# A change to a kernel

A Trainium2 kernel in raw Bass. Each change is traced through the code before it is run; then its result is given, and at the end why.

## The kernel

This version passes the check below.

~~~python
from contextlib import ExitStack
import concourse.bass as bass
from concourse import mybir
F32 = mybir.dt.float32
BF16 = mybir.dt.bfloat16
I32 = mybir.dt.int32
ALU = mybir.AluOpType
ACT = mybir.ActivationFunctionType
AX_X = mybir.AxisListType.X
P = 128
G = 4
C = 10
LC = 2 * C
SHARED = 12
GROUPS = [(0, 4), (4, 4), (8, 2)]
EPS = 1e-5
def build(nc, x, src, dst, edge_attr, edge_w, edge_w2, W1, b1, W2, b2, Wq, Wk, Wv, out):
    N, F = x.shape
    E = edge_attr.shape[0]
    HID = W1.shape[1]
    HEADS, FH, _ = Wq.shape
    SB = E // P // G
    T = SB * G
    TF = E // P - T
    TL = T + TF
    TAIL = E - P * TL
    assert 0 < TF < G and 0 < TAIL < P
    CHUNKS = N // P // (2 * C) * 2
    COLS = CHUNKS * C
    REST = (N - P * COLS) // C
    assert REST * C == N - P * COLS and 0 < REST <= 32 and CHUNKS % 4 == 2
    SPARE = G * P
    CF = C * F
    LCHUNKS = CHUNKS // 2
    agg_src = nc.dram_tensor("agg_src", (N + SPARE, F), F32).ap()
    agg_dst = nc.dram_tensor("agg_dst", (N + SPARE, F), F32).ap()
    agg = [agg_src, agg_dst]
    x1 = nc.dram_tensor("x1", (N, F), F32).ap()
    acc = nc.dram_tensor("acc", (N + SPARE, F), F32).ap()
    def main_nodes(a):
        return a[0:P * COLS, :].rearrange("(p j) f -> p (j f)", p=P)
    def rest_nodes(a):
        return a[P * COLS:N, :].rearrange("(p j) f -> p (j f)", p=REST)
    def is_rest(q):
        return isinstance(q, int) and q == CHUNKS
    def rows(q):
        return REST if is_rest(q) else P
    def chunk_of(a, q):
        return rest_nodes(a) if is_rest(q) else main_nodes(a)[:, bass.ds(q * CF, CF)]
    def last_pass_chunk(a, q):
        return rest_nodes(a) if isinstance(q, int) and q == LCHUNKS else main_nodes(a)[:, bass.ds(q * LC * F, LC * F)]
    def size(pre, q):
        last, nodes = (CHUNKS, C) if pre == "a_" else (LCHUNKS, LC)
        return (REST, C) if isinstance(q, int) and q == last else (P, nodes)
    def is_tail(k):
        return isinstance(k, int) and k == SB
    def tiles(k):
        return TF + 1 if is_tail(k) else G
    def cols(table, k):
        return table[:, T:TL + 1] if is_tail(k) else table[:, bass.ds(k * G, G)]
    ZR = 2 * SHARED
    ZW = (N + SPARE) * F // P // ZR
    assert ZW * P * ZR == (N + SPARE) * F and ZW >= G * F and SHARED % 4 == 0
    with ExitStack() as ctx:
        def sb(name, shape, dt=F32):
            return ctx.enter_context(nc.sbuf_tensor(name, shape, dt))
        def sem(name):
            return ctx.enter_context(nc.semaphore(name))
        def slots_of(make, name, *args, slots=2):
            return [make(f"{name}{n}", *args) for n in range(slots)]
        def for_chains(make, name, *args, slots=2):
            return [slots_of(make, f"{name}{c}_", *args, slots=slots) for c in "sd"]
        zeros = sb("zeros", [P, ZW])
        ident = sb("ident", [P, P])
        earlier = sb("earlier", [P, G * P])
        w1 = sb("w1", [2 * F, HID])
        w2 = sb("w2", [HID, F])
        b1c = sb("b1c", [HID, 1])
        b2r = sb("b2r", [P, F])
        wqkv = sb("wqkv", [F, 3 * F])
        eps = sb("eps", [P, 1])
        idx_i = [sb("src_i", [P, TL + 1], I32), sb("dst_i", [P, TL + 1], I32)]
        idx_f = [sb("src_f", [P, TL + 1]), sb("dst_f", [P, TL + 1])]
        to_spare = [sb("src_spare", [P, TL + 1]), sb("dst_spare", [P, TL + 1])]
        spare_i = sb("spare_i", [P, G], I32)
        spare_f = sb("spare_f", [P, G])
        ew = sb("ew", [P, TL + 1])
        ew2 = sb("ew2", [P, TL + 1])
        weight = sb("weight", [P, TL + 1])
        attr = slots_of(sb, "attr", [P, G * F])
        col = for_chains(sb, "col", [P, G], slots=4)
        same = for_chains(sb, "same", [P, G * G * P], BF16)
        parts = slots_of(sb, "parts", [P, 3, G * F], BF16)
        left = slots_of(sb, "left", [P, G * F])
        rank = for_chains(sb, "rank", [P, G])
        move = for_chains(sb, "move", [P, G], slots=4)
        target = for_chains(sb, "target", [P, G], I32, slots=4)
        pay = for_chains(sb, "pay", [P, G * F], slots=4)
        gidx = slots_of(sb, "gidx", [P, G], I32, slots=4)
        xg = slots_of(sb, "xg", [P, G * F], slots=4)
        xgT = slots_of(sb, "xgT", [F, G * P])
        k_sb = slots_of(sb, "k_sb", [P, G * F])
        qk = slots_of(sb, "qk", [P, G * F])
        alpha = slots_of(sb, "alpha", [P, G * HEADS])
        alpha_w = slots_of(sb, "alpha_w", [P, G * HEADS])
        msg = slots_of(sb, "msg", [P, G * F])
        def views(tile, n):
            w = tile.shape[1] // n
            return [tile[:, k * w:(k + 1) * w] for k in range(n)]
        sums_in = sb("sums_in", [P, 8 * CF])
        x_and_sum = sb("x_and_sum", [P, 8 * CF])
        x_and_out = sb("x_and_out", [P, 8 * CF])
        as_in, ad_in = views(sums_in, 8)[0:4], views(sums_in, 8)[4:8]
        xa = views(x_and_sum, 4)
        x_in, xb = views(x_and_out, 8)[0:4], views(x_and_out, 8)[4:8]
        xaT = slots_of(sb, "xaT", [2 * F, 4 * P])
        hT = slots_of(sb, "hT", [HID, 4 * P])
        res = slots_of(sb, "res", [P, CF])
        dev = slots_of(sb, "dev", [P, CF], slots=4)
        sq = slots_of(sb, "sq", [P, LC * F])
        total = slots_of(sb, "total", [P, LC])
        sqsum = slots_of(sb, "sqsum", [P, LC])
        std = slots_of(sb, "std", [P, LC])
        folded = slots_of(sb, "folded", [P, LC * F // 2])
        rstd = slots_of(sb, "rstd", [P, LC], slots=4)
        y_out = slots_of(sb, "y_out", [P, CF], slots=4)
        last_in, last_out = views(sums_in, 4), views(x_and_out, 4)
        norm = {"a_": (dev, y_out), "f_": (views(x_and_sum, 4), last_out)}
        pairs = [ctx.enter_context(nc.psum_tensor(f"pair{b}", [P, 1024], F32)) for b in range(4)]
        banks = [pairs[b // 2][:, b % 2 * 512:b % 2 * 512 + 512] for b in range(8)]
        row_ps = [[banks[0], banks[1]], [banks[2], banks[3]]]
        sum_ps = [[banks[4], banks[5]], [banks[6], banks[7]]]
        QKV = 256
        qkv_ps = [pairs[1][:, 0:G * QKV].rearrange("p (g f) -> p g f", f=QKV),
                  pairs[3][:, 0:G * QKV].rearrange("p (g f) -> p g f", f=QKV)]
        xgT_ps = [pairs[1][0:F, 0:G * P], pairs[3][0:F, 0:G * P]]
        xaT_ps = banks[0:2]
        h_ps = banks[2:4]
        y_ps = [banks[4:6], banks[6:8]]
        HALF = C // 2
        S = {name: sem(name) for name in (
            "zero_made src_zeroed dst_zeroed dense_consts idx_loaded filled ident_made mask_made spare_made table_step tables_made "
            "wqkv_zero wqkv_loaded eps_made "
            "a_x_copied a_prepped a_turned a_turn_sb a_h a_h_sb a_y a_res a_sum a_dev a_sq a_sqsum a_std a_rstd a_out "
            "attr_high attr_left attr_mid attr_split msg_high msg_left msg_mid msg_split "
            "m_gidx m_turned m_turn_sb m_qkv m_k_sb m_qk m_alpha m_alpha_w m_msg "
            "f_fold f_sum f_dev f_sq f_sqsum f_std f_rstd f_out").split()}
        attr_in = slots_of(sem, "attr_in")
        a_in = slots_of(sem, "a_in", slots=4)
        a_stored = slots_of(sem, "a_stored", slots=4)
        m_got = slots_of(sem, "m_got")
        f_in = slots_of(sem, "f_in", slots=4)
        f_stored = slots_of(sem, "f_stored", slots=4)
        chain = [{n: sem(f"{n}_{c}") for n in
                  ("col", "row", "same", "moved", "target", "sum", "pay", "scatter", "landed")}
                 for c in ("s1", "d1", "s2")]
        block = ctx.enter_context(nc.Block())
        def at(i, off):
            return 4 * i + off, off % 2, 2 * i + off // 2
        last_of = {"a_": CHUNKS, "f_": LCHUNKS}
        def exists(step, last):
            return not isinstance(step, int) or 0 <= step <= last
        def reuse(eng, semaphore, count):
            if not isinstance(count, int) or count > 0:
                eng.wait_ge(semaphore, count)
        def v3(tile, n, inner=F):
            return tile.rearrange("p (c f) -> p c f", f=inner)
        @block.sync
        def _(sp):
            def clear(a, first, runs, zeroed):
                share = a.rearrange("n f -> (n f)").rearrange("(p r w) -> p r w", p=P, r=ZR)
                sp.dma_start(share[:, bass.ds(first, runs), :],
                             zeros[:, :].unsqueeze(1).to_broadcast([P, runs, ZW])).then_inc(zeroed, 16)
            sp.wait_ge(S["zero_made"], 1)
            clear(agg_src, 0, ZR // 2, S["src_zeroed"])
            for table, a in ((idx_i[0], src), (idx_i[1], dst), (ew, edge_w), (ew2, edge_w2)):
                for n, lo, hi in ((P, 0, T), (P, T, TL), (TAIL, TL, TL + 1)):
                    sp.dma_start(table[0:n, lo:hi], a[P * lo:P * lo + n * (hi - lo)].rearrange(
                        "(p t) -> p t", p=n)).then_inc(S["idx_loaded"], 16)
            attr_main = edge_attr[0:P * T, :].rearrange("(p t) f -> p (t f)", p=P)
            def load_attr(i, off):
                k, s, _ = at(i, off)
                reuse(sp, S["attr_split"], k - 1)
                if is_tail(k):
                    sp.dma_start(attr[s][:, 0:TF * F], edge_attr[P * T:P * TL, :].rearrange(
                        "(p t) f -> p (t f)", p=P)).then_inc(attr_in[s], 16)
                    sp.dma_start(attr[s][0:TAIL, TF * F:(TF + 1) * F], edge_attr[P * TL:E, :]).then_inc(attr_in[s], 16)
                else:
                    sp.dma_start(attr[s][:, :], attr_main[:, bass.ds(k * G * F, G * F)]).then_inc(attr_in[s], 16)
            load_attr(0, 0)
            load_attr(0, 1)
            clear(agg_src, ZR // 2, ZR - ZR // 2, S["src_zeroed"])
            sp.dma_start(acc[N:N + SPARE, :].rearrange("(p g) f -> p (g f)", p=P),
                         zeros[:, 0:G * F]).then_inc(S["dst_zeroed"], 16)
            sp.wait_ge(S["src_zeroed"], 32)
            def shared_step(i, off):
                k, s, _ = at(i, off)
                load_attr(i, off + 2)
                reuse(sp, chain[1]["scatter"], 16 * G * k)
                clear(agg_dst, 2 * k, 1, S["dst_zeroed"])
                sp.wait_ge(chain[0]["scatter"], 16 * G * k + 16 * G)
                clear(agg_dst, 2 * k + 1, 1, S["dst_zeroed"])
            for n in range(4):
                shared_step(0, n)
            with sp.Fori(1, SHARED // 4) as i:
                for n in range(4):
                    shared_step(i, n)
            with sp.Fori(SHARED // 4, SB // 4 - 1) as i:
                for n in range(4):
                    load_attr(i, n + 2)
            for k in range(SB // 4 * 4 - 2, SB + 1):
                load_attr(0, k)
            sp.wait_ge(chain[0]["scatter"], 16 * (TL + 1))
            sp.wait_ge(chain[1]["scatter"], 16 * (TL + 1))
            def load_nodes(i, off):
                q, s, _ = at(i, off)
                reuse(sp, S["a_x_copied"], q - 3)
                reuse(sp, S["a_prepped"], q - 3)
                for tile, a in ((x_in, x), (as_in, agg_src), (ad_in, agg_dst)):
                    sp.dma_start(tile[off % 4][0:rows(q), :], chunk_of(a, q)).then_inc(a_in[off % 4], 16)
            for n in range(8):
                load_nodes(0, n)
            with sp.Fori(2, CHUNKS // 4) as i:
                for n in range(4):
                    load_nodes(i, n)
            for q in range(CHUNKS // 4 * 4, CHUNKS + 1):
                load_nodes(0, q)
            sp.wait_ge(chain[2]["scatter"], 16 * (TL + 1))
            def load_acc(i, off):
                q, s, _ = at(i, off)
                reuse(sp, S["f_dev"], q - 3)
                reuse(sp, S["f_fold"], q - 3)
                n, c = size("f_", q)
                sp.dma_start(last_in[off % 4][0:n, 0:c * F], last_pass_chunk(acc, q)).then_inc(f_in[off % 4], 16)
            for n in range(8):
                load_acc(0, n)
            with sp.Fori(2, LCHUNKS // 4) as i:
                for n in range(4):
                    load_acc(i, n)
            for q in range(LCHUNKS // 4 * 4, LCHUNKS + 1):
                load_acc(0, q)
            for s in range(4):
                sp.wait_ge(f_stored[s], 16 * ((LCHUNKS - s) // 4 + 1))
        @block.gpsimd
        def _(pool):
            nc.gpsimd.memset(ident[:, :], 0.0).then_inc(S["filled"], 1)
            nc.gpsimd.memset(earlier[:, :], 1.0).then_inc(S["filled"], 1)
            pool.wait_ge(S["filled"], 2)
            nc.gpsimd.affine_select(out=ident[:, :], in_=ident[:, :], compare_op=ALU.not_equal, fill=1.0, base=0,
                                    pattern=[[-1, P]], channel_multiplier=1).then_inc(S["ident_made"], 1)
            own = earlier[:, (G - 1) * P:G * P]
            nc.gpsimd.affine_select(out=own, in_=own, compare_op=ALU.is_ge, fill=0.0, base=0,
                                    pattern=[[-1, P]], channel_multiplier=1).then_inc(S["mask_made"], 1)
            nc.gpsimd.iota(spare_i[:, :], pattern=[[P, G]], base=N, channel_multiplier=1).then_inc(S["spare_made"], 1)
            def scatter(ch, dest, c, i, off):
                k, s, _ = at(i, off)
                sm = chain[ch]
                pool.wait_ge(sm["pay"], k + 1)
                if not isinstance(k, int) or k > 0:
                    pool.wait_ge(sm["scatter"], 16 * G * k)
                    pool.sem_inc(sm["landed"], 1)
                for g in range(tiles(k)):
                    nc.gpsimd.indirect_dma_start(
                        dest[:, :], bass.IndirectOffsetOnAxis(ap=target[c][off % 4][:, g:g + 1], axis=0),
                        pay[c][off % 4][:, g * F:(g + 1) * F], None, compute_op=ALU.add).then_inc(sm["scatter"], 16)
            def sums_step(i, off):
                for c in (0, 1):
                    scatter(c, agg[c], c, i, off)
            def shared_step(i, off):
                k, s, _ = at(i, off)
                reuse(pool, chain[1]["scatter"], 16 * G * k)
                scatter(0, agg_src, 0, i, off)
                pool.wait_ge(chain[0]["scatter"], 16 * G * k + 16 * G)
                scatter(1, agg_src, 1, i, off)
            pool.wait_ge(S["src_zeroed"], 32)
            for n in range(4):
                shared_step(0, n)
            with pool.Fori(1, SHARED // 4) as i:
                for n in range(4):
                    shared_step(i, n)
            pool.wait_ge(chain[1]["scatter"], 16 * G * SHARED)
            pool.wait_ge(S["dst_zeroed"], 16 * (2 * SHARED + 1))
            with pool.Fori(SHARED // 4, SB // 4) as i:
                for n in range(4):
                    sums_step(i, n)
            for k in range(SB // 4 * 4, SB + 1):
                sums_step(0, k)
            def prep(i, off):
                q, s, m = at(i, off)
                n = rows(q)
                pool.wait_ge(a_in[off % 4], 48 * (i + off // 4 + 1))
                reuse(pool, S["a_turned"], 3 * (q - 3))
                nc.gpsimd.tensor_tensor(xa[off % 4][0:n, :].rearrange("p (c f) -> p c f", c=C)[:, :, F:2 * F],
                                        v3(as_in[off % 4][0:n, :], n), v3(ad_in[off % 4][0:n, :], n), ALU.add)
                reuse(pool, S["a_res"], q - 3)
                nc.gpsimd.tensor_tensor(v3(xb[off % 4][0:n, :], n), v3(x_in[off % 4][0:n, :], n),
                                        b2r[0:n, :].unsqueeze(1).to_broadcast([n, C, F]),
                                        ALU.add).then_inc(S["a_prepped"], 1)
            def scale(pre, stored, per_store, i, off):
                q, s, m = at(i, off)
                n, c = size(pre, q)
                dev, y = norm[pre]
                pool.wait_ge(S[pre + "rstd"], q + 1)
                reuse(pool, stored[off % 4], per_store * (i + off // 4))
                nc.gpsimd.tensor_tensor(v3(y[off % 4][0:n, 0:c * F], n), v3(dev[off % 4][0:n, 0:c * F], n),
                                        rstd[off % 4][0:n, 0:c].unsqueeze(2).to_broadcast([n, c, F]),
                                        ALU.mult).then_inc(S[pre + "out"], 1)
            def dense_step(i, off):
                if exists(at(i, off)[0], CHUNKS):
                    prep(i, off)
                if exists(at(i, off - 4)[0], CHUNKS):
                    scale("a_", a_stored, 32, i, off - 4)
            pool.wait_ge(S["dense_consts"], 64)
            for n in range(8):
                dense_step(0, n)
            with pool.Fori(2, CHUNKS // 4) as i:
                for n in range(4):
                    dense_step(i, n)
            for q in range(CHUNKS // 4 * 4, CHUNKS + 5):
                dense_step(0, q)
            def gather(i, off):
                k, s, m = at(i, off)
                for g in range(tiles(k)):
                    n = TAIL if is_tail(k) and g == TF else P
                    nc.gpsimd.indirect_dma_start(
                        xg[off % 4][0:n, g * F:(g + 1) * F], None, x1[:, :],
                        bass.IndirectOffsetOnAxis(ap=gidx[off % 4][0:n, g:g + 1], axis=0)).then_inc(m_got[s], 16)
            def attend_step(i, off):
                k = at(i, off)[0]
                if exists(k, SB):
                    pool.wait_ge(S["m_gidx"], k + 1)
                if exists(at(i, off - 4)[0], SB):
                    scatter(2, acc, 0, i, off - 4)
                if exists(k, SB):
                    gather(i, off)
            for s in range(4):
                pool.wait_ge(a_stored[s], 32 * ((CHUNKS - s) // 4 + 1))
            for n in range(4):
                attend_step(0, n)
            with pool.Fori(1, SB // 4) as i:
                for n in range(4):
                    attend_step(i, n)
            for k in range(SB // 4 * 4, SB + 5):
                attend_step(0, k)
            def fold(i, off):
                q, s, _ = at(i, off)
                if not exists(q, LCHUNKS):
                    return
                n, c = size("f_", q)
                pool.wait_ge(f_in[off % 4], 16 * (i + off // 4 + 1))
                reuse(pool, S["f_sum"], q - 1)
                x3 = v3(last_in[off % 4][0:n, 0:c * F], n)
                nc.gpsimd.tensor_tensor(v3(folded[s][0:n, 0:c * F // 2], n, F // 2), x3[:, :, 0:F // 2], x3[:, :, F // 2:F],
                                        ALU.add).then_inc(S["f_fold"], 1)
            def last_step(i, off):
                fold(i, off + 1)
                if exists(at(i, off - 2)[0], LCHUNKS):
                    scale("f_", f_stored, 16, i, off - 2)
            fold(0, 0)
            for n in range(8):
                last_step(0, n)
            with pool.Fori(2, LCHUNKS // 4) as i:
                for n in range(4):
                    last_step(i, n)
            for q in range(LCHUNKS // 4 * 4, LCHUNKS + 3):
                last_step(0, q)
        @block.scalar
        def _(act):
            act.dma_start(w1[:, :], W1).then_inc(S["dense_consts"], 16)
            act.dma_start(w2[:, :], W2).then_inc(S["dense_consts"], 16)
            act.dma_start(b1c[:, :], b1.rearrange("(h o) -> h o", o=1)).then_inc(S["dense_consts"], 16)
            act.dma_start(b2r[:, :], b2.rearrange("(o f) -> o f", o=1).to_broadcast([P, F])).then_inc(S["dense_consts"], 16)
            act.wait_ge(S["wqkv_zero"], 1)
            for n, w in enumerate((Wq, Wk, Wv)):
                for h in range(HEADS):
                    act.dma_start(wqkv[h * FH:(h + 1) * FH, n * F + h * FH:n * F + (h + 1) * FH],
                                 w[h]).then_inc(S["wqkv_loaded"], 16)
            def stage_col(ch, c, i, off):
                k, s, _ = at(i, off)
                reuse(act, chain[ch]["target"], k - 3)
                nc.scalar.copy(col[c][off % 4][:, 0:tiles(k)], cols(idx_f[c], k)).then_inc(chain[ch]["col"], 1)
            def copy_pay(ch, c, i, off):
                k, s, _ = at(i, off)
                act.wait_ge(chain[ch]["sum"], k + 1)
                act.wait_ge(chain[ch]["target"], k + 1)
                reuse(act, chain[ch]["landed"], k - 3)
                w = tiles(k) * F
                nc.scalar.copy(pay[c][off % 4][:, 0:w], sum_ps[c][s][:, 0:w]).then_inc(chain[ch]["pay"], 1)
            def sums_step(i, off):
                for c in (0, 1):
                    if exists(at(i, off)[0], SB):
                        stage_col(c, c, i, off)
                for c in (0, 1):
                    if exists(at(i, off - 1)[0], SB):
                        copy_pay(c, c, i, off - 1)
            act.wait_ge(S["tables_made"], 1)
            for n in range(4):
                sums_step(0, n)
            with act.Fori(1, SB // 4) as i:
                for n in range(4):
                    sums_step(i, n)
            for k in range(SB // 4 * 4, SB + 2):
                sums_step(0, k)
            def copy_turned(i, n3):
                q, g, u = 4 * i + n3 // 3, n3 % 3, n3 % 2
                w = GROUPS[g][1] * rows(q)
                act.wait_ge(S["a_turned"], 3 * q + g + 1)
                reuse(act, S["a_h"], 3 * q + g - 1)
                nc.scalar.copy(xaT[u][:, 0:w], xaT_ps[u][:, 0:w]).then_inc(S["a_turn_sb"], 1)
            def relu(i, n3):
                q, g, u = 4 * i + n3 // 3, n3 % 3, n3 % 2
                if not exists(q, CHUNKS):
                    return
                w = GROUPS[g][1] * rows(q)
                act.wait_ge(S["a_h"], 3 * q + g + 1)
                reuse(act, S["a_y"], 3 * q + g - 1)
                nc.scalar.activation(hT[u][:, 0:w], h_ps[u][:, 0:w], ACT.Relu,
                                     bias=b1c[:, 0:1]).then_inc(S["a_h_sb"], 1)
            def square(pre, i, off):
                q, s, _ = at(i, off)
                if not exists(q, last_of[pre]):
                    return
                n, c = size(pre, q)
                act.wait_ge(S[pre + "dev"], q + 1)
                reuse(act, S[pre + "sqsum"], q - 1)
                nc.scalar.activation(sq[s][0:n, 0:c * F], norm[pre][0][off % 4][0:n, 0:c * F],
                                     ACT.Square).then_inc(S[pre + "sq"], 1)
            def root(pre, i, off):
                q, s, _ = at(i, off)
                if not exists(q, last_of[pre]):
                    return
                n, c = size(pre, q)
                act.wait_ge(S[pre + "sqsum"], q + 1)
                reuse(act, S[pre + "rstd"], q - 1)
                nc.scalar.activation(std[s][0:n, 0:c], sqsum[s][0:n, 0:c], ACT.Sqrt, scale=1.0 / F,
                                     bias=eps[0:n, 0:1]).then_inc(S[pre + "std"], 1)
            def store(pre, dests, stored, i, off):
                q, s, _ = at(i, off)
                if not exists(q, last_of[pre]):
                    return
                act.wait_ge(S[pre + "out"], q + 1)
                n, c = size(pre, q)
                for dest in dests:
                    act.dma_start(chunk_of(dest, q) if pre == "a_" else last_pass_chunk(dest, q),
                                  norm[pre][1][off % 4][0:n, 0:c * F]).then_inc(stored[off % 4], 16)
            def dense_step(i, off):
                here = exists(at(i, off)[0], CHUNKS)
                for g in range(3):
                    if here:
                        copy_turned(i, 3 * off + g)
                    relu(i, 3 * off + g - 1)
                    if g == 0:
                        square("a_", i, off - 2)
                root("a_", i, off - 2)
                store("a_", (x1, acc), a_stored, i, off - 3)
            act.wait_ge(S["dense_consts"], 64)
            act.wait_ge(S["eps_made"], 1)
            for n in range(8):
                dense_step(0, n)
            with act.Fori(2, CHUNKS // 4) as i:
                for n in range(4):
                    dense_step(i, n)
            for q in range(CHUNKS // 4 * 4, CHUNKS + 4):
                dense_step(0, q)
            def stage_gather(i, off):
                k, s, m = at(i, off)
                reuse(act, m_got[s], 16 * G * m)
                reuse(act, S["m_turned"], k - 3)
                nc.scalar.copy(gidx[off % 4][:, 0:tiles(k)], cols(idx_f[1], k)).then_inc(S["m_gidx"], 1)
            def copy_turned_edges(i, off):
                k, s, _ = at(i, off)
                w = tiles(k)
                act.wait_ge(S["m_turned"], k + 1)
                reuse(act, S["m_qkv"], k - 1)
                nc.scalar.copy(xgT[s][:, 0:w * P], xgT_ps[s][:, 0:w * P]).then_inc(S["m_turn_sb"], 1)
            def copy_k(i, off):
                k, s, _ = at(i, off)
                w = tiles(k)
                act.wait_ge(S["m_qkv"], k + 1)
                reuse(act, S["m_qk"], k - 1)
                nc.scalar.copy(v3(k_sb[s][:, 0:w * F], P), qkv_ps[s][:, 0:w, F:2 * F]).then_inc(S["m_k_sb"], 1)
            def attend_step(i, off):
                if exists(at(i, off)[0], SB):
                    stage_col(2, 0, i, off)
                if exists(at(i, off + 2)[0], SB):
                    stage_gather(i, off + 2)
                if exists(at(i, off)[0], SB):
                    copy_turned_edges(i, off)
                if exists(at(i, off - 1)[0], SB):
                    copy_pay(2, 0, i, off - 1)
                if exists(at(i, off)[0], SB):
                    copy_k(i, off)
            stage_gather(0, 0)
            stage_gather(0, 1)
            for n in range(4):
                attend_step(0, n)
            with act.Fori(1, SB // 4 - 1) as i:
                for n in range(4):
                    attend_step(i, n)
            for k in range(SB // 4 * 4 - 4, SB + 2):
                attend_step(0, k)
            def last_step(i, off):
                square("f_", i, off)
                root("f_", i, off - 1)
                store("f_", (out,), f_stored, i, off - 3)
            for n in range(8):
                last_step(0, n)
            with act.Fori(2, LCHUNKS // 4) as i:
                for n in range(4):
                    last_step(i, n)
            for q in range(LCHUNKS // 4 * 4, LCHUNKS + 4):
                last_step(0, q)
        @block.tensor
        def _(pe):
            def turn_cols(ch, c, i, off):
                k, s, _ = at(i, off)
                pe.wait_ge(chain[ch]["col"], k + 1)
                reuse(pe, chain[ch]["same"], k - 1)
                for g in range(tiles(k)):
                    last = nc.tensor.transpose(row_ps[c][s][:, g * P:(g + 1) * P],
                                               col[c][off % 4][:, g:g + 1].to_broadcast([P, P]), ident[:, :])
                last.then_inc(chain[ch]["row"], 1)
            def sum_same(ch, c, i, off):
                k, s, _ = at(i, off)
                pe.wait_ge(chain[ch]["same"], k + 1)
                reuse(pe, chain[ch]["pay"], k - 1)
                for a in range(tiles(k)):
                    for b in range(a, tiles(k)):
                        at_b = b * G * P + a * P
                        for part in range(3):
                            last = nc.tensor.matmul(sum_ps[c][s][:, a * F:(a + 1) * F],
                                                    same[c][s][:, at_b:at_b + P],
                                                    parts[s][:, part, b * F:(b + 1) * F],
                                                    start=(b == a and part == 0),
                                                    stop=(b == tiles(k) - 1 and part == 2))
                last.then_inc(chain[ch]["sum"], 1)
            def sums_step(i, off):
                for c in (0, 1):
                    if exists(at(i, off)[0], SB):
                        turn_cols(c, c, i, off)
                if exists(at(i, off - 1)[0], SB):
                    pe.wait_ge(S["attr_split"], at(i, off - 1)[0] + 1)
                    for c in (0, 1):
                        sum_same(c, c, i, off - 1)
            pe.wait_ge(S["ident_made"], 1)
            for n in range(4):
                sums_step(0, n)
            with pe.Fori(1, SB // 4) as i:
                for n in range(4):
                    sums_step(i, n)
            for k in range(SB // 4 * 4, SB + 2):
                sums_step(0, k)
            def turn_nodes(i, n3):
                q, g, u = 4 * i + n3 // 3, n3 % 3, n3 % 2
                if not exists(q, CHUNKS):
                    return
                s, n = (n3 // 3) % 2, rows(q)
                if g == 0:
                    pe.wait_ge(S["a_x_copied"], q + 1)
                    pe.wait_ge(S["a_prepped"], q + 1)
                reuse(pe, S["a_turn_sb"], 3 * q + g - 1)
                c0, nc_ = GROUPS[g]
                for c in range(nc_):
                    last = nc.tensor.transpose(xaT_ps[u][:, c * n:(c + 1) * n],
                                               xa[n3 // 3 % 4][0:n, (c0 + c) * 2 * F:(c0 + c + 1) * 2 * F], ident[0:n, 0:n])
                last.then_inc(S["a_turned"], 1)
            def hidden(i, n3):
                q, g, u = 4 * i + n3 // 3, n3 % 3, n3 % 2
                if not exists(q, CHUNKS):
                    return
                w = GROUPS[g][1] * rows(q)
                pe.wait_ge(S["a_turn_sb"], 3 * q + g + 1)
                reuse(pe, S["a_h_sb"], 3 * q + g - 1)
                nc.tensor.matmul(h_ps[u][:, 0:w], w1[:, :], xaT[u][:, 0:w], start=True,
                                 stop=True).then_inc(S["a_h"], 1)
            def project(i, n3):
                q, g, u = 4 * i + n3 // 3, n3 % 3, n3 % 2
                if not exists(q, CHUNKS):
                    return
                s, n = (n3 // 3) % 2, rows(q)
                pe.wait_ge(S["a_h_sb"], 3 * q + g + 1)
                if g == 0:
                    reuse(pe, S["a_res"], q - 1)
                c0, nc_ = GROUPS[g]
                for c in range(nc_):
                    half, at_c = (c0 + c) // HALF, (c0 + c) % HALF * F
                    last = nc.tensor.matmul(y_ps[s][half][0:n, at_c:at_c + F], hT[u][:, c * n:(c + 1) * n],
                                            w2[:, :], start=True, stop=True)
                last.then_inc(S["a_y"], 1)
            def dense_step(i, off):
                for g in range(3):
                    turn_nodes(i, 3 * off + g)
                    hidden(i, 3 * off + g - 1)
                    project(i, 3 * off + g - 2)
            pe.wait_ge(S["dense_consts"], 64)
            for n in range(8):
                dense_step(0, n)
            with pe.Fori(2, CHUNKS // 4) as i:
                for n in range(4):
                    dense_step(i, n)
            for q in range(CHUNKS // 4 * 4, CHUNKS + 2):
                dense_step(0, q)
            def turn_edges(i, off):
                k, s, m = at(i, off)
                for g in range(tiles(k)):
                    last = nc.tensor.transpose(xgT_ps[s][:, g * P:(g + 1) * P], xg[off % 4][:, g * F:(g + 1) * F],
                                               ident[:, :])
                last.then_inc(S["m_turned"], 1)
            def project_edges(i, off):
                k, s, m = at(i, off)
                pe.wait_ge(S["m_turn_sb"], k + 1)
                for g in range(tiles(k)):
                    last = nc.tensor.matmul(qkv_ps[s][:, g, 0:3 * F], xgT[s][:, g * P:(g + 1) * P], wqkv[:, :],
                                            start=True, stop=True)
                last.then_inc(S["m_qkv"], 1)
            def attend_step(i, off):
                k, s, m = at(i, off)
                if exists(k, SB):
                    pe.wait_ge(m_got[s], 16 * G * m + 16 * tiles(k))
                    reuse(pe, S["m_msg"], k - 1)
                    turn_cols(2, 0, i, off)
                    turn_edges(i, off)
                if exists(at(i, off - 1)[0], SB):
                    pe.wait_ge(S["msg_split"], at(i, off - 1)[0] + 1)
                    sum_same(2, 0, i, off - 1)
                if exists(k, SB):
                    project_edges(i, off)
            pe.wait_ge(S["wqkv_loaded"], 16 * 3 * HEADS)
            for n in range(4):
                attend_step(0, n)
            with pe.Fori(1, SB // 4) as i:
                for n in range(4):
                    attend_step(i, n)
            for k in range(SB // 4 * 4, SB + 2):
                attend_step(0, k)
        @block.vector
        def _(dve):
            nc.vector.memset(zeros[:, :], 0.0).then_inc(S["zero_made"], 1)
            nc.vector.memset(wqkv[:, :], 0.0).then_inc(S["wqkv_zero"], 1)
            nc.vector.memset(eps[:, :], EPS).then_inc(S["eps_made"], 1)
            nc.vector.memset(weight[:, TL:TL + 1], 0.0)
            dve.wait_ge(S["spare_made"], 1)
            nc.vector.tensor_copy(spare_f[:, :], spare_i[:, :]).then_inc(S["table_step"], 1)
            dve.wait_ge(S["table_step"], 1)
            dve.wait_ge(S["idx_loaded"], 16 * 12)
            for c in (0, 1):
                nc.vector.tensor_copy(idx_f[c][:, 0:TL], idx_i[c][:, 0:TL])
                nc.vector.tensor_copy(idx_f[c][:, TL:TL + 1], spare_f[:, TF:TF + 1]).then_inc(S["table_step"], 1)
            dve.wait_ge(S["table_step"], 3)
            for c in (0, 1):
                nc.vector.tensor_copy(idx_f[c][0:TAIL, TL:TL + 1],
                                      idx_i[c][0:TAIL, TL:TL + 1]).then_inc(S["table_step"], 1)
            for n, lo, hi in ((P, 0, TL), (TAIL, TL, TL + 1)):
                nc.vector.scalar_tensor_tensor(out=weight[0:n, lo:hi], in0=ew[0:n, lo:hi], scalar=float(FH) ** -0.5,
                                               in1=ew2[0:n, lo:hi], op0=ALU.mult, op1=ALU.mult)
            dve.wait_ge(S["table_step"], 5)
            for c in (0, 1):
                nc.vector.tensor_tensor(to_spare[c][:, 0:T].rearrange("p (k g) -> p k g", g=G),
                                        spare_f[:, :].unsqueeze(1).to_broadcast([P, SB, G]),
                                        idx_f[c][:, 0:T].rearrange("p (k g) -> p k g", g=G), ALU.subtract)
                last = nc.vector.tensor_tensor(to_spare[c][:, T:TL + 1], spare_f[:, 0:TF + 1],
                                               idx_f[c][:, T:TL + 1], ALU.subtract)
            last.then_inc(S["tables_made"], 1)
            dve.wait_ge(S["tables_made"], 1)
            dve.wait_ge(S["mask_made"], 1)
            def compare(ch, c, i, off):
                k, s, _ = at(i, off)
                sm, t = chain[ch], tiles(k)
                dve.wait_ge(sm["row"], k + 1)
                reuse(dve, sm["sum"], k - 1)
                for b in range(t):
                    w = (b + 1) * P
                    last = nc.vector.scalar_tensor_tensor(
                        out=same[c][s][:, b * G * P:b * G * P + w], in0=row_ps[c][s][:, 0:w],
                        scalar=col[c][off % 4][:, b:b + 1], in1=earlier[:, G * P - w:G * P],
                        op0=ALU.is_equal, op1=ALU.mult, accum_out=rank[c][s][:, b:b + 1])
                last.then_inc(sm["same"], 1)
                dve.wait_ge(sm["same"], k + 1)
                nc.vector.scalar_tensor_tensor(out=move[c][off % 4][:, 0:t], in0=rank[c][s][:, 0:t], scalar=1.5,
                                               in1=cols(to_spare[c], k), op0=ALU.is_gt,
                                               op1=ALU.mult).then_inc(sm["moved"], 1)
                dve.wait_ge(sm["moved"], k + 1)
                reuse(dve, sm["landed"], k - 3)
                nc.vector.tensor_tensor(target[c][off % 4][:, 0:t], move[c][off % 4][:, 0:t], col[c][off % 4][:, 0:t],
                                        ALU.add).then_inc(sm["target"], 1)
            def split(name, value, i, off):
                k, s, _ = at(i, off)
                w = tiles(k) * F
                high, mid, low = (parts[s][:, part, 0:w] for part in range(3))
                nc.vector.tensor_copy(high, value[s][:, 0:w]).then_inc(S[name + "_high"], 1)
                dve.wait_ge(S[name + "_high"], k + 1)
                nc.vector.tensor_tensor(left[s][:, 0:w], value[s][:, 0:w], high, ALU.subtract).then_inc(S[name + "_left"], 1)
                dve.wait_ge(S[name + "_left"], k + 1)
                nc.vector.tensor_copy(mid, left[s][:, 0:w]).then_inc(S[name + "_mid"], 1)
                dve.wait_ge(S[name + "_mid"], k + 1)
                nc.vector.tensor_tensor(low, left[s][:, 0:w], mid, ALU.subtract).then_inc(S[name + "_split"], 1)
            def sums_step(i, off):
                k, s, m = at(i, off)
                dve.wait_ge(attr_in[s], 16 * (m + 1) + 16 * is_tail(k))
                for c in (0, 1):
                    reuse(dve, chain[c]["sum"], k - 1)
                split("attr", attr, i, off)
                for c in (0, 1):
                    compare(c, c, i, off)
            for n in range(4):
                sums_step(0, n)
            with dve.Fori(1, SB // 4) as i:
                for n in range(4):
                    sums_step(i, n)
            for k in range(SB // 4 * 4, SB + 1):
                sums_step(0, k)
            def deviate(pre, value, summed, width, i, off):
                q, s, _ = at(i, off)
                n, c = size(pre, q)
                nc.vector.tensor_reduce(total[s][0:n, 0:c], v3(summed[0:n, 0:c * width], n, width), AX_X,
                                        ALU.add).then_inc(S[pre + "sum"], 1)
                dve.wait_ge(S[pre + "sum"], q + 1)
                reuse(dve, S[pre + "out"], q - 3)
                nc.vector.scalar_tensor_tensor(out=v3(norm[pre][0][off % 4][0:n, 0:c * F], n),
                                               in0=total[s][0:n, 0:c].unsqueeze(2).to_broadcast([n, c, F]),
                                               scalar=-1.0 / F, in1=v3(value[0:n, 0:c * F], n), op0=ALU.mult,
                                               op1=ALU.add).then_inc(S[pre + "dev"], 1)
            def sum_squares(pre, i, off):
                q, s, _ = at(i, off)
                if not exists(q, last_of[pre]):
                    return
                n, c = size(pre, q)
                dve.wait_ge(S[pre + "sq"], q + 1)
                nc.vector.tensor_reduce(sqsum[s][0:n, 0:c], v3(sq[s][0:n, 0:c * F], n), AX_X,
                                        ALU.add).then_inc(S[pre + "sqsum"], 1)
            def invert(pre, i, off):
                q, s, _ = at(i, off)
                if not exists(q, last_of[pre]):
                    return
                n, c = size(pre, q)
                dve.wait_ge(S[pre + "std"], q + 1)
                reuse(dve, S[pre + "out"], q - 3)
                nc.vector.reciprocal(rstd[off % 4][0:n, 0:c], std[s][0:n, 0:c]).then_inc(S[pre + "rstd"], 1)
            def copy_x(i, off):
                q, s, m = at(i, off)
                n = rows(q)
                dve.wait_ge(a_in[off % 4], 48 * (i + off // 4 + 1))
                reuse(dve, S["a_turned"], 3 * (q - 3))
                nc.vector.tensor_copy(xa[off % 4][0:n, :].rearrange("p (c f) -> p c f", c=C)[:, :, 0:F],
                               v3(x_in[off % 4][0:n, :], n)).then_inc(S["a_x_copied"], 1)
            def dense_step(i, off):
                if exists(at(i, off + 2)[0], CHUNKS):
                    copy_x(i, off + 2)
                sum_squares("a_", i, off - 1)
                q, s, _ = at(i, off)
                if exists(q, CHUNKS):
                    n = rows(q)
                    dve.wait_ge(S["a_prepped"], q + 1)
                    dve.wait_ge(S["a_y"], 3 * q + 3)
                    for half in (0, 1):
                        lo = half * HALF * F
                        last = nc.vector.tensor_tensor(res[s][0:n, lo:lo + HALF * F], y_ps[s][half][0:n, 0:HALF * F],
                                                       xb[off % 4][0:n, lo:lo + HALF * F], ALU.add)
                    last.then_inc(S["a_res"], 1)
                    dve.wait_ge(S["a_res"], q + 1)
                    deviate("a_", res[s], res[s], F, i, off)
                invert("a_", i, off - 1)
            copy_x(0, 0)
            copy_x(0, 1)
            for n in range(8):
                dense_step(0, n)
            with dve.Fori(2, CHUNKS // 4) as i:
                for n in range(4):
                    dense_step(i, n)
            for q in range(CHUNKS // 4 * 4, CHUNKS + 2):
                dense_step(0, q)
            def message(i, off):
                k, s, _ = at(i, off)
                t = tiles(k)
                dve.wait_ge(S["m_k_sb"], k + 1)
                nc.vector.tensor_tensor(v3(qk[s][:, 0:t * F], P),
                                        qkv_ps[s][:, 0:t, 0:F],
                                        v3(k_sb[s][:, 0:t * F], P), ALU.mult).then_inc(S["m_qk"], 1)
                dve.wait_ge(S["m_qk"], k + 1)
                nc.vector.tensor_reduce(alpha[s][:, 0:t * HEADS],
                                        qk[s][:, 0:t * F].rearrange("p (h f) -> p h f", f=FH), AX_X,
                                        ALU.add).then_inc(S["m_alpha"], 1)
                dve.wait_ge(S["m_alpha"], k + 1)
                nc.vector.tensor_tensor(alpha_w[s][:, 0:t * HEADS].rearrange("p (g h) -> p g h", h=HEADS),
                                        alpha[s][:, 0:t * HEADS].rearrange("p (g h) -> p g h", h=HEADS),
                                        cols(weight, k).unsqueeze(2).to_broadcast([P, t, HEADS]),
                                        ALU.mult).then_inc(S["m_alpha_w"], 1)
                dve.wait_ge(S["m_alpha_w"], k + 1)
                nc.vector.tensor_tensor(msg[s][:, 0:t * F].rearrange("p (g h f) -> p g h f", g=t, f=FH),
                                        qkv_ps[s][:, 0:t, 2 * F:3 * F].rearrange("p g (h f) -> p g h f", f=FH),
                                        alpha_w[s][:, 0:t * HEADS].rearrange("p (g h) -> p g h", h=HEADS)
                                        .unsqueeze(3).to_broadcast([P, t, HEADS, FH]),
                                        ALU.mult).then_inc(S["m_msg"], 1)
            def attend_step(i, off):
                compare(2, 0, i, off)
                message(i, off)
                dve.wait_ge(S["m_msg"], at(i, off)[0] + 1)
                split("msg", msg, i, off)
            for n in range(4):
                attend_step(0, n)
            with dve.Fori(1, SB // 4) as i:
                for n in range(4):
                    attend_step(i, n)
            for k in range(SB // 4 * 4, SB + 1):
                attend_step(0, k)
            def last_step(i, off):
                q, s, m = at(i, off)
                if exists(q, LCHUNKS):
                    dve.wait_ge(f_in[off % 4], 16 * (i + off // 4 + 1))
                    dve.wait_ge(S["f_fold"], q + 1)
                    deviate("f_", last_in[off % 4], folded[s], F // 2, i, off)
                sum_squares("f_", i, off - 1)
                invert("f_", i, off - 2)
            for n in range(8):
                last_step(0, n)
            with dve.Fori(2, LCHUNKS // 4) as i:
                for n in range(4):
                    last_step(i, n)
            for q in range(LCHUNKS // 4 * 4, LCHUNKS + 3):
                last_step(0, q)
_INS = ["x", "src", "dst", "edge_attr_64", "edge_weight", "edge_weight_n2", "L0_gnn_W1", "L0_gnn_b1", "L0_gnn_W2",
        "L0_gnn_b2", "L1_gnn_Wq", "L1_gnn_Wk", "L1_gnn_Wv"]
def kernel(**inputs):
    import numpy as _np
    import concourse.bacc as _bacc
    from concourse import mybir as _mybir
    from concourse.bass_utils import run_bass_kernel_spmd as _run
    nc = _bacc.Bacc("TRN2", target_bir_lowering=False, num_devices=1)
    arrays, args = {}, []
    for name in _INS:
        a = _np.ascontiguousarray(inputs[name])
        arrays[f"in_{name}"] = a
        args.append(nc.dram_tensor(f"in_{name}", a.shape, _mybir.dt.from_np(a.dtype), kind="ExternalInput").ap())
    out = nc.dram_tensor("out_0", inputs["x"].shape, _mybir.dt.float32, kind="ExternalOutput").ap()
    build(nc, *args, out)
    r = _run(nc, [arrays], core_ids=[0])
    return r.results[0]["out_0"]
~~~

## The check

Each version is built for the chip and then run in the instruction-level simulator with its race detector on. The run must end, and the outputs must be finite and agree with the reference within bounds. A version can fail by a data race, a semaphore race, a deadlock, NaN or inf, wrong values, a read of memory that it has not written, or a refusal by the build. The simulator fills memory that was never written with NaN and refuses most reads of bytes that still belong to an earlier tile.

## Change 1, to the kernel above

~~~diff
--- before.py
+++ after.py
@@ -11,7 +11,7 @@
 G = 4
 C = 10
 LC = 2 * C
-SHARED = 12
+SHARED = 8
 GROUPS = [(0, 4), (4, 4), (8, 2)]
 EPS = 1e-5
 def build(nc, x, src, dst, edge_attr, edge_w, edge_w2, W1, b1, W2, b2, Wq, Wk, Wv, out):
@@ -196,9 +196,9 @@
             def shared_step(i, off):
                 k, s, _ = at(i, off)
                 load_attr(i, off + 2)
-                reuse(sp, chain[1]["scatter"], 16 * G * k)
+                reuse(sp, chain[1]["scatter"], 16 * G * k - 32)
                 clear(agg_dst, 2 * k, 1, S["dst_zeroed"])
-                sp.wait_ge(chain[0]["scatter"], 16 * G * k + 16 * G)
+                sp.wait_ge(chain[0]["scatter"], 16 * G * k + 16 * G - 32)
                 clear(agg_dst, 2 * k + 1, 1, S["dst_zeroed"])
             for n in range(4):
                 shared_step(0, n)
~~~

### Trace

1. The diff, hunk by hunk.
   - `SHARED = 12` becomes 8. This touches `ZR`, `ZW`, the size of `zeros`, all `clear` shapes, and the trip counts in the sync and gpsimd blocks.
   - `reuse(sp, chain[1]["scatter"], 16 * G * k - 32)` lowers a sync wait on `scatter_d1`, before `clear(agg_dst, 2 * k, ...)`.
   - `sp.wait_ge(chain[0]["scatter"], 16 * G * k + 16 * G - 32)` lowers a sync wait on `scatter_s1`, before `clear(agg_dst, 2 * k + 1, ...)`.

2. Constants. `ZR = 2 * SHARED` goes from 24 to 16. Does `assert ZW * P * ZR == (N + SPARE) * F` still hold? N is not printed. The asserts need N//2560 odd, N mod 2560 at most 320, and, with F = 64, N+512 a multiple of 48. N = 100000 fits: CHUNKS = 78, REST = 16, 100512/48 = 2094. There the new `ZW` is 100512/32 = 3141, and 3141·128·16 = 6432768 = 100512·64. For that N it holds, and `SHARED % 4 == 0` holds. N itself stays an inference.

3. Space. `zeros` grows from 2094·4 = 8376 B to 12564 B, by 4188 B per partition. With F = 64 and HID at most 128, the other fixed tensors come to about 162632 B: `same` 16384, `pay` 8192, the three dense buffers 61440, `dev`, `sq` and `y_out` 30720, `res` and `folded` 10240, and the rest smaller. Nine tables add 36·(TL+1) B. With E = 100000, TL = 781 gives 28152 B, so the total is 203348 B against about 212992 B. E is not printed; a TL of roughly 1050 to 1165 would fit before and not after. This leaves a small risk of refusal, not a finding.

4. Coverage of the clears. `agg_src` gets runs 0–7 and 8–15, since `ZR // 2` is 8. `agg_dst` gets runs 2k and 2k+1 for k = 0..7, so 0..15, all of it. `dst_zeroed` receives 16 clears plus the `acc` spare store: 17·16 = 272. Pool waits `16 * (2 * SHARED + 1)` = 272. These agree.

5. Trip counts. Both sides run k = 0..3 unrolled and `Fori(1, 2)` for 4..7. Pool then waits `scatter_d1` at 512 and continues from i = 2; sync continues `load_attr` from i = 2. The attribute loads stay one continuous sequence. `scatter_d1` at 512 equals 8 steps of four DMAs. This closes.

6. Do earlier clears touch memory in use? During shared steps both chains scatter to `agg_src`: `scatter(0, agg_src, 0, i, off)` and `scatter(1, agg_src, 1, i, off)`. Clears write only `agg_dst`. The first scatter there follows pool's wait for 272. There is no data race from the earlier pacing, and the line `pool.wait_ge(S["dst_zeroed"], ...)` closes it.

7. The lowered waits, first trip, k = 0. The first is `reuse` with −32, an integer not above zero, so it emits nothing. The second waits `scatter_s1` at 32. Pool issues four indirect DMAs in the `for g in range(tiles(k))` loop, each `.then_inc(sm["scatter"], 16)`, with no wait between them. Which increments bring the value to 32? The Trainium skill, on DMA, says SWDGE spreads a +1 over 16 engines, that nothing orders DMAs across engines, and that with several in flight on one semaphore an intermediate value does not tell which landed. DMAs 0 and 1, or 2 and 3, or pieces of all four can supply 32. Before, the wait was 64, the whole batch, met only by all four.

8. Middle trip, k = 5: sync waits `scatter_d1` at 288. Steps 0..4 total 320. Pool's `pool.wait_ge(sm["scatter"], 16 * G * k)` makes 256 settled before step 4's four DMAs start, so 288 lies in the midst of that batch. The `scatter_s1` wait is 352, between 320 and 384. At k = 7 they are 416 (384 to 448) and 480 (448 to 512). Every one lands mid-batch.

9. Could the queue order rescue it? All four come from gpsimd, but the Trainium skill's DMA page denies completion order for DMAs on one queue. Could sync always arrive late, with the batch complete? Nothing makes it: sync has only a load and a clear to issue, and pool may be waiting on `pay`. The increments stay unordered with the wait. A deadlock does not arise, since each threshold is lower than one that was already reachable.

10. Other counted waits sit at batch ends: `idx_loaded` at 192, `src_zeroed` at 32, `m_got` at a full step. The new ones are the exception. Values should stay right, because the waits only pace. The likely first failure is the semaphore race at the `scatter_s1` wait for 32. A space refusal is a lesser possibility.

Verdict before the run: it fails with a semaphore race (chance of passing: 13 in 100).

### Result

The version failed with a semaphore race.

~~~text
SemaphoreRace: SP (I-75) waits for semaphore $181 scatter_s1 >= 32, which can be met by Pool (I-395) (incremented it to 16), Pool (I-398) (incremented it to 32) and also by Pool (I-401) (incremented it to 48), Pool (I-404) (incremented it to 64): on hardware the wait may pass after either.
~~~

## Trying a fix

Step 7 found this: SP's wait for `scatter_s1` >= 32 can be met by any part of Pool's first batch, I-395 to I-404. Step 8 shows the same slip on `scatter_d1`. Both thresholds must fall on batch ends, so each is lowered by a whole batch instead of 32.

~~~diff
--- before.py
+++ after.py
@@ -197,7 +197,7 @@
                 k, s, _ = at(i, off)
                 load_attr(i, off + 2)
-                reuse(sp, chain[1]["scatter"], 16 * G * k - 32)
+                reuse(sp, chain[1]["scatter"], 16 * G * k - 16 * G)
                 clear(agg_dst, 2 * k, 1, S["dst_zeroed"])
-                sp.wait_ge(chain[0]["scatter"], 16 * G * k + 16 * G - 32)
+                reuse(sp, chain[0]["scatter"], 16 * G * k)
                 clear(agg_dst, 2 * k + 1, 1, S["dst_zeroed"])
             for n in range(4):
~~~

Each remaining wait counts whole batches, and `scatter` waits for `16 * G * k` before it issues the next batch, so uncounted increments follow the counted ones. At k = 0 neither wait is emitted. The clears may run earlier, but they write only `agg_dst`, which Pool touches after `dst_zeroed` reaches 272. The build already accepted `SHARED = 8`. A second fault hidden behind the first is the small risk left. Chance of passing: 93 in 100.

The patched version passed the check.

The run confirms that whole-batch thresholds clear the message; no chip run was made. The patch cures the fault and keeps the looser pacing: against the version before the change, each wait is now one batch of 64 lower, where the change took 32. What it gives up is the change's half-batch setting. The `scatter_d1` line had the same slip, but no run tested either hunk alone.

## Why change 1 failed

The Trainium skill's DMA page gives the rule: nothing orders DMAs across engines, so with several in flight on one semaphore only a full count says what has landed. Before the change both waits stood at batch ends, 64k and 64k + 64, and Pool's `pool.wait_ge(sm["scatter"], 16 * G * k)` kept the next batch out. The change moved them to 64k - 32 and 64k + 32, halfway through a batch whose four DMAs have no wait between them.

On a chip the wait could indeed pass early, but only clears of `agg_dst`, and attribute loads that keep their own wait on `attr_split`, would start sooner. The scatters then running go to `agg_src`, and Pool waits for `dst_zeroed` at `16 * (2 * SHARED + 1)` before touching `agg_dst`. By the code the data stays right, so only the checker objects; not run on a chip.

The trace in hindsight. Steps 7 to 9 decided it, and the thresholds that step 8 lists do fall mid-batch. Step 9's "sync has only a load and a clear to issue" leaves out that `load_attr` also waits, at the first trip for `attr_split` >= 1; the finding stands without it. Step 2 guessed N and step 3 guessed E, neither printed; the run reached the simulator and the patched version passed with `SHARED = 8`, so the assert and the space doubt are settled for the real shapes.

To carry over. When a wait on a semaphore shared by several unordered DMAs is lowered, check that every increment it does not count is ordered after the counted ones or after the wait, even where the wait merely paces other work. Here only a threshold at a batch end meets that.
